# A change to a kernel

A Trainium2 kernel in Tile for eight cores. Each change is traced through the code before it is run; then its result is given, and at the end why.

## The inputs

From the reference program:

~~~python
kernel_name = 'mk_decoder_postln_d1_seqx_r8_ae8476'
~~~

The reference program's inputs, by name, type and shape, before any split over the cores:

~~~text
x: bfloat16 [16, 56, 128]
ctx_1024: bfloat16 [16, 1500, 128]
mask_1x1xSxS2_ff0: bfloat16 [1, 1, 56, 1500]
L0_attn_Wq: bfloat16 [128, 128]
L0_attn_bq: bfloat16 [128]
L0_attn_Wk: bfloat16 [128, 128]
L0_attn_bk: bfloat16 [128]
L0_attn_Wv: bfloat16 [128, 128]
L0_attn_bv: bfloat16 [128]
L0_attn_Wo: bfloat16 [128, 128]
L0_attn_bo: bfloat16 [128]
L0_attn_slopes: bfloat16 [16]
L0_xattn_Wq: bfloat16 [128, 128]
L0_xattn_bq: bfloat16 [128]
L0_xattn_Wk: bfloat16 [128, 128]
L0_xattn_bk: bfloat16 [128]
L0_xattn_Wv: bfloat16 [128, 128]
L0_xattn_bv: bfloat16 [128]
L0_xattn_Wo: bfloat16 [128, 128]
L0_xattn_bo: bfloat16 [128]
L0_ffn_shared_w1: bfloat16 [512, 128]
L0_ffn_shared_b1: bfloat16 [512]
L0_ffn_shared_w2: bfloat16 [128, 512]
L0_ffn_shared_b2: bfloat16 [128]
L0_ffn_router_w: bfloat16 [8, 128]
L0_ffn_router_b: bfloat16 [8]
L0_ffn_spec_w1: bfloat16 [8, 512, 128]
L0_ffn_spec_b1: bfloat16 [8, 512]
L0_ffn_spec_w2: bfloat16 [8, 128, 512]
L0_ffn_spec_b2: bfloat16 [8, 128]
~~~

## The kernel

This version passes the check below.

~~~python
import math
import ml_dtypes
import numpy as np
import concourse.bass as bass
import concourse.tile as tile
from concourse import mybir
BF = mybir.dt.bfloat16
F32 = mybir.dt.float32
AF = mybir.ActivationFunctionType
ALU = mybir.AluOpType
AX = mybir.AxisListType
NB = 2
Q = 56
TOK = NB * Q
D = 128
KT = 12
KP = 125
SK = 1500
NE = 8
FF = 512
REM = 12
EPS = 1e-5
GROUPS = [list(range(8))]
CORES = ("core_a", "core_b", "hbm")
def input_shard_spec():
    return {
        "x": (CORES, None, None),
        "ctx_1024": (CORES, None, None),
        "L0_ffn_spec_w1": (CORES, None, None),
        "L0_ffn_spec_w2": (CORES, None, None),
    }
def _tables():
    p = np.arange(128)
    own = ((p[:, None] % 64) // 8 == np.arange(8)[None, :]).astype(np.float32)
    kpos = np.zeros((128, 64), np.float32)
    lim = np.zeros((128, 2), np.float32)
    for base in (0, 64):
        kpos[base, :Q] = np.arange(Q) - (Q - 1)
        kpos[base + 1, :Q] = np.arange(Q)
        lim[base, 1] = 3e38
        lim[base + 1, 0] = -3e38
    m4 = ((p[:, None] % 32) // 8 == np.arange(4)[None, :]).astype(np.float32)
    eq = (p[:, None] % 64 == np.arange(Q)[None, :]).astype(np.float32)
    bt = np.concatenate([np.eye(128, dtype=np.float32), own, kpos, lim, m4, eq], axis=1)
    return bt.astype(ml_dtypes.bfloat16)
LO, HI = 1e-25, 1e20
SLOW = (3, 6, 9, 13, 16, 18)
FOLD = (2, 5, 8, 11)
COUNTS = ((2 * Q, 0, 2, SK // 2), (Q, 2, 2, 32), (128, 4, 4, 224))
def kernel(tc, ins, outs):
    nc = tc.nc
    PE, DVE, ACT, POOL, SP = nc.tensor, nc.vector, nc.scalar, nc.gpsimd, nc.sync
    ins = {k: v[tuple(slice(None) for _ in v.shape)] for k, v in ins.items()}
    out = outs[0][:, :, :]
    bt_np = _tables()
    bt_d = nc.inline_tensor(bt_np, name="bt_tab")
    NBT = bt_np.shape[1]
    with (
        tc.sbuf_pool(name="cst", bufs=1) as cst,
        tc.sbuf_pool(name="wrk", bufs=1) as wrk,
        tc.sbuf_pool(name="prob", bufs=3) as prob,
        tc.manual_schedule(),
    ):
        psA_cm = tc.psum_pool(name="psA", bufs=1)
        psA = psA_cm.__enter__()
        def bank(slot, name, dtype=F32):
            return psA.tile([128, 512] if dtype == F32 else [128, 1024], dtype, name=name, tag=f"a{slot}", bufs=1)
        bt = cst.tile([128, NBT], BF, name="bt")
        x_sb = cst.tile([TOK, D], BF, name="x_sb")
        w1 = [cst.tile([128, D], BF, name=f"w1_{i}") for i in range(4)]
        w2 = [cst.tile([128, D], BF, name=f"w2_{i}") for i in range(4)]
        ctxT = [cst.tile([128, SK], BF, name=f"ctxT{b}") for b in range(NB)]
        ctxr = cst.tile([NB * REM, D], BF, name="ctxr")
        bcol = [cst.tile([128, 1], BF, name=f"bcol{i}") for i in range(6)]
        sl = cst.tile([128, 8], BF, name="sl")
        msk = cst.tile([2 * Q, SK // 2], BF, name="msk")
        mskt = cst.tile([128, len(FOLD) * KP], BF, name="mskt")
        rtw = cst.tile([NE, D], BF, name="rtw")
        shw1 = cst.tile([128, 4, D], BF, name="shw1")
        shw2 = cst.tile([128, FF], BF, name="shw2")
        spw1 = cst.tile([128, 4, D], BF, name="spw1")
        spw2 = cst.tile([128, FF], BF, name="spw2")
        zrow = cst.tile([128, 3, D], BF, name="zrow")
        b2m = cst.tile([128, D], BF, name="b2m")
        b1r = cst.tile([128, D], BF, name="b1r")
        ones = cst.tile([128, 32], BF, name="ones")
        one0 = cst.tile([128, TOK], BF, name="one0")
        epsc = cst.tile([128, 1], F32, name="epsc")
        mhalf = cst.tile([128, 1], F32, name="mhalf")
        xT = wrk.tile([128, NB, 64], BF, name="xT")
        v1 = wrk.tile([128, 16, NB, 9], BF, name="v1")
        combp = wrk.tile([128, 128], BF, name="combp")
        warmer = cst.tile([128, 512], BF, name="warmer")
        SP.dma_start(out=x_sb[:], in_=ins["x"].rearrange("b q d -> (b q) d"))
        ACT.dma_start(out=bt[:], in_=bt_d[:, :])
        SP.dma_start(out=w1[0][:], in_=ins["L0_attn_Wq"])
        ACT.dma_start(out=w1[1][:], in_=ins["L0_attn_Wk"])
        ACT.preload_act_table_set("natural_log_exp_and_others")
        SP.dma_start(out=w1[2][:], in_=ins["L0_attn_Wv"])
        SP.dma_start(out=w2[1][:], in_=ins["L0_xattn_Wk"])
        SP.dma_start_transpose(out=ctxT[0][:, :SK - REM], in_=ins["ctx_1024"][0, :SK - REM])
        ACT.dma_start(out=w1[3][:], in_=ins["L0_attn_Wo"])
        ACT.dma_start(out=w2[2][:], in_=ins["L0_xattn_Wv"])
        SP.dma_start(out=ctxr[:], in_=ins["ctx_1024"][:, SK - REM:])
        SP.dma_start(out=w2[0][:], in_=ins["L0_xattn_Wq"])
        for h in range(2):
            SP.dma_start(out=msk[Q * h:Q * h + Q], in_=ins["mask_1x1xSxS2_ff0"][0, 0, :, SK // 2 * h:SK // 2 * (h + 1)])
        SP.dma_start(out=spw1[:], in_=ins["L0_ffn_spec_w1"][0].rearrange("(c p) d -> p c d", c=4))
        SP.dma_start(out=spw2[:], in_=ins["L0_ffn_spec_w2"][0])
        SP.dma_start_transpose(out=ctxT[1][:, :SK - REM], in_=ins["ctx_1024"][1, :SK - REM])
        SP.dma_start(out=shw1[:], in_=ins["L0_ffn_shared_w1"].rearrange("(c p) d -> p c d", c=4))
        SP.dma_start(out=shw2[:], in_=ins["L0_ffn_shared_w2"])
        SP.dma_start(out=w2[3][:], in_=ins["L0_xattn_Wo"])
        for r in range(2):
            SP.dma_start(out=mskt[64 * r:64 * r + Q].rearrange("q (t k) -> q t k", k=KP),
                         in_=ins["mask_1x1xSxS2_ff0"][0, 0].rearrange("q (t s k) -> q t s k", s=3, k=KP)[:, :, 2])
        def bias_col(i, n):
            POOL.dma_start(out=bcol[i][:], in_=ins[n].unsqueeze(1))
        for r in range(2):
            POOL.dma_start(out=sl[64 * r:64 * r + 64, :],
                           in_=ins["L0_attn_slopes"][8 * r:8 * r + 8].unsqueeze(0).to_broadcast([64, 8]))
        bias_col(0, "L0_attn_bq")
        bias_col(1, "L0_attn_bk")
        bias_col(2, "L0_attn_bv")
        bias_col(3, "L0_xattn_bk")
        DVE.memset(zrow[:], 0.0)
        POOL.dma_start(out=zrow[0:1, 0], in_=ins["L0_attn_bo"].unsqueeze(0))
        slr = cst.tile([128, 8, Q], BF, name="slr")
        lim = bt[:, 200:202]
        POOL.tensor_scalar(out=slr[:], in0=sl[:].unsqueeze(2).to_broadcast([128, 8, Q]), scalar1=lim[:, 0:1],
                           scalar2=lim[:, 1:2], op0=ALU.max, op1=ALU.min)
        bias_col(4, "L0_xattn_bq")
        bias_col(5, "L0_xattn_bv")
        DVE.memset(xT[:], 0.0)
        DVE.memset(v1[:], 0.0)
        for b in range(NB):
            DVE.memset(v1[64 * b:64 * b + Q, :, b, 8:9], 1.0)
        DVE.memset(epsc[:], EPS)
        DVE.memset(one0[:], 0.0)
        DVE.memset(one0[0:1, :], 1.0)
        DVE.memset(b1r[:], 0.0)
        DVE.memset(b2m[:], 0.0)
        DVE.memset(combp[:], 0.0)
        DVE.memset(combp[:, 8:9], 1.0)
        DVE.memset(ones[:], 1.0)
        DVE.memset(mhalf[:], -0.5)
        DVE.memset(warmer[:], 0.0)
        POOL.dma_start(out=zrow[0:1, 1], in_=ins["L0_xattn_bo"].unsqueeze(0))
        POOL.dma_start(out=b2m[0:8], in_=ins["L0_ffn_spec_b2"])
        POOL.dma_start(out=b2m[8:9], in_=ins["L0_ffn_shared_b2"].unsqueeze(0))
        POOL.dma_start(out=zrow[0:1, 2, :NE], in_=ins["L0_ffn_router_b"].unsqueeze(0))
        POOL.dma_start(out=rtw[:], in_=ins["L0_ffn_router_w"])
        POOL.dma_start(out=b1r[0:4], in_=ins["L0_ffn_shared_b1"].rearrange("(c p) -> c p", c=4))
        POOL.dma_start(out=b1r[4:36], in_=ins["L0_ffn_spec_b1"].rearrange("e (c p) -> (e c) p", c=4))
        o = 0
        ident = bt[:, o:o + 128]; o += 128
        own8 = bt[:, o:o + 8]; o += 8
        kpos = bt[:, o:o + 64]; o += 64
        lim = bt[:, o:o + 2]; o += 2
        m4 = bt[:, o:o + 4]; o += 4
        eq = bt[:, o:o + Q]; o += Q
        bv2 = cst.tile([128, TOK], BF, name="bv2")
        POOL.tensor_copy(out=bv2[:], in_=bcol[5][:].to_broadcast([128, TOK]))
        eqr = cst.tile([128, 8, Q], BF, name="eqr")
        POOL.tensor_copy(out=eqr[:], in_=eq.unsqueeze(1).to_broadcast([128, 8, Q]))
        cnt = wrk.tile([128, 8], F32, name="cnt")
        want = wrk.tile([128, 8], F32, name="want")
        raw = wrk.tile([2 * Q, 2], F32, name="raw")
        junk = wrk.tile([128, SK // 2], BF, name="junk")
        POOL.memset(cnt[:], 0.0)
        POOL.memset(want[:], 0.0)
        for p, c, n, v in COUNTS:
            POOL.memset(want[:p, c:c + n], float(v))
        band = cst.tile([128, 36, TOK], BF, name="band")
        for e in range(9):
            POOL.tensor_copy(out=band[:, 4 * e:4 * e + 4],
                             in_=ident[:, 4 * e:4 * e + 4].unsqueeze(2).to_broadcast([128, 4, TOK]))
        def ln_stats(r, name):
            st = wrk.tile([TOK, 6], F32, name=name + "_st")
            mv = wrk.tile([TOK, 2], F32, name=name + "_mv")
            DVE.bn_stats(out=st[:], in_=r)
            DVE.bn_aggr(out=mv[:], in_=st[:])
            return mv
        def rstd_act(mv, name):
            rs = wrk.tile([TOK, 1], F32, name=name + "_rs")
            lv = wrk.tile([TOK, 1], F32, name=name + "_lv")
            ACT.activation(out=lv[:], in_=mv[:, 1:2], func=AF.Ln, bias=epsc[:TOK, 0:1])
            ACT.activation(out=rs[:], in_=lv[:], func=AF.Exp, scale=-0.5)
            return rs
        def normalise(mv, rs, r, o):
            DVE.tensor_scalar(out=o, in0=r, scalar1=mv[:, 0:1], scalar2=rs[:, 0:1], op0=ALU.subtract, op1=ALU.mult)
        def w_T(slot, w, name, evict):
            pt = bank(slot, name + "_p", BF)
            PE.transpose(pt[:, :D], w[:], ident)
            t = cst.tile([128, D], BF, name=name)
            evict(t[:], pt[:, :D])
            return t[:]
        def by_dve(o, i):
            DVE.tensor_copy(out=o, in_=i)
        def by_act(o, i):
            ACT.activation(out=o, in_=i, func=AF.Copy)
        def q_scale(qps, bias, name):
            qs = wrk.tile([128, TOK], BF, name=name + "_s")
            DVE.tensor_scalar(out=qs[:], in0=qps, scalar1=bias, scalar2=1.0 / math.sqrt(8.0), op0=ALU.add, op1=ALU.mult)
            return qs
        def q_block(qs, b, name):
            t = wrk.tile([128, 8, Q], BF, name=f"{name}_{b}")
            DVE.tensor_tensor(out=t[:], in0=qs[:, Q * b:Q * b + Q].unsqueeze(1).to_broadcast([128, 8, Q]),
                              in1=own[:], op=ALU.mult)
            return t
        def warm(slot, n, w=128):
            scratch = bank(slot, "scratch")
            for _ in range(n):
                PE.matmul(scratch[:, :w], ident, warmer[:, :w], start=True, stop=True)
        own = cst.tile([128, 8, Q], BF, name="own")
        k2 = [cst.tile([128, SK], BF, name=f"k2_{b}") for b in range(NB)]
        v2 = [cst.tile([KP, KT, D], BF, name=f"v2_{b}") for b in range(NB)]
        def keys(slot, b, h, evict):
            t = bank(slot, f"pk2_{b}{h}")
            PE.matmul(t[:, :500], wk2T, ctxT[b][:, 500 * h:500 * h + 500], start=True, stop=True)
            if evict == "act":
                ACT.activation(out=k2[b][:, 500 * h:500 * h + 500], in_=t[:, :500], func=AF.Identity, bias=bcol[3][:, 0:1])
            else:
                DVE.tensor_scalar(out=k2[b][:, 500 * h:500 * h + 500], in0=t[:, :500], scalar1=bcol[3][:, 0:1],
                                  scalar2=None, op0=ALU.add)
        def values_mm(b, h, t):
            for i in range(4):
                k = 4 * h + i
                PE.matmul(t[:KP, 128 * i:128 * i + 128], ctxT[b][:, KP * k:KP * k + KP], wv2T, start=True, stop=True)
        def values_out(b, h, t):
            DVE.tensor_copy(out=v2[b][:, 4 * h:4 * h + 4].rearrange("p t d -> p (t d)"), in_=t[:KP, :])
        px = bank(0, "px", BF)
        PE.transpose(px[:, :TOK], x_sb[:], ident[:TOK, :TOK])
        DVE.tensor_copy(out=xT[:, :, :Q], in_=px[:, :TOK].rearrange("p (b q) -> p b q", b=NB))
        wqT = w_T(1, w1[0], "wqT", by_dve)
        DVE.tensor_copy(out=own[:], in_=own8.unsqueeze(2).to_broadcast([128, 8, Q]))
        wkT = w_T(2, w1[1], "wkT", by_act)
        xTf = xT[:].rearrange("p b q -> p (b q)")
        pq = bank(4, "pq")
        PE.matmul(pq[:, :128], wqT, xTf, start=True, stop=True)
        pk = bank(5, "pk")
        PE.matmul(pk[:, :128], wkT, xTf, start=True, stop=True)
        kT = wrk.tile([128, NB, 64], BF, name="kT")
        qs1 = wrk.tile([128, NB, Q], BF, name="qs1")
        DVE.tensor_scalar(out=qs1[:], in0=pq[:, :128].rearrange("p (b q) -> p b q", b=NB)[:, :, :Q], scalar1=bcol[0][:, 0:1],
                          scalar2=1.0 / math.sqrt(8.0), op0=ALU.add, op1=ALU.mult)
        ACT.activation(out=kT[:].rearrange("p b q -> p (b q)"), in_=pk[:, :128], func=AF.Identity, bias=bcol[1][:, 0:1])
        qs1f = qs1[:].rearrange("p b q -> p (b q)")
        qb1 = [q_block(qs1f, b, "qb1") for b in range(NB)]
        wvT = w_T(3, w1[2], "wvT", by_act)
        s1 = [bank(6 + r, f"s1_{r}") for r in range(2)]
        def self_scores(b):
            for r in range(2):
                PE.matmul(s1[r][64 * b:64 * b + 64, :448], kT[64 * r:64 * r + 64, b],
                          qb1[b][64 * r:64 * r + 64].rearrange("p h q -> p (h q)"), start=True, stop=False)
        self_scores(0)
        pv = bank(0, "pv")
        PE.matmul(pv[:, :D], xTf, wvT, start=True, stop=True)
        self_scores(1)
        for r in range(2):
            for b in range(NB):
                PE.matmul(s1[r][64 * b:64 * b + 64, :448], kpos[64 * r:64 * r + 64, :],
                          slr[64 * r:64 * r + 64].rearrange("p h q -> p (h q)"), start=False, stop=True)
        for b in range(NB):
            DVE.tensor_copy(out=v1[64 * b:64 * b + Q, :, b, 0:8], in_=pv[64 * b:64 * b + Q, :D].rearrange("p (h d) -> p h d", d=8))
        p1 = wrk.tile([128, 2, 8, Q], BF, name="p1")
        for r in range(2):
            ACT.activation(out=p1[:, r].rearrange("p h q -> p (h q)"), in_=s1[r][:, :448], func=AF.Exp)
        wk2T = w_T(1, w2[1], "wk2T", by_dve)
        woT = w_T(2, w1[3], "woT", by_dve)
        prx = bank(3, "prx", BF)
        PE.transpose(prx[:, :NB * REM], ctxr[:], ident[:NB * REM, :NB * REM])
        for b in range(NB):
            DVE.tensor_copy(out=ctxT[b][:, SK - REM:], in_=prx[:, REM * b:REM * b + REM])
        wv2T = w_T(4, w2[2], "wv2T", by_dve)
        wq2T = w_T(0, w2[0], "wq2T", by_dve)
        pn = bank(5, "pn")
        for r in range(2):
            for h in range(8):
                e = 8 * r + h
                PE.matmul(pn[:Q, 18 * e:18 * e + 18], p1[:, r, h], v1[:, e].rearrange("p b n -> p (b n)"), start=True, stop=True)
        pn4 = pn[:Q, :288].rearrange("p (h b n) -> p h b n", h=16, b=NB)
        rd1 = wrk.tile([Q, 16, NB], F32, name="rd1")
        DVE.reciprocal(out=rd1[:], in_=pn4[:, :, :, 8])
        on1 = wrk.tile([Q, NB, 16, 8], BF, name="on1")
        DVE.tensor_tensor(out=on1[:].rearrange("p b h d -> p h b d"), in0=pn4[:, :, :, 0:8],
                          in1=rd1[:].unsqueeze(3).to_broadcast([Q, 16, NB, 8]), op=ALU.mult)
        keys(6, 0, 0, "act")
        keys(7, 0, 1, "act")
        pot = bank(2, "pot", BF)
        for b in range(NB):
            PE.transpose(pot[:, Q * b:Q * b + Q], on1[:, b].rearrange("p h d -> p (h d)"), ident[:Q, :Q])
        oT = wrk.tile([128, TOK], BF, name="oT")
        DVE.tensor_scalar(out=oT[:], in0=pot[:, :TOK], scalar1=bcol[2][:, 0:1], scalar2=None, op0=ALU.add)
        po1 = bank(3, "po1")
        PE.matmul(po1[:TOK, :D], ident[:TOK, :TOK], x_sb[:], start=True, stop=False)
        PE.matmul(po1[:TOK, :D], one0[:], zrow[:, 0], start=False, stop=False)
        keys(1, 0, 2, "act")
        PE.matmul(po1[:TOK, :D], oT[:], woT, start=False, stop=True)
        mv1 = ln_stats(po1[:TOK, :D], "ln1")
        rs1 = rstd_act(mv1, "ln1")
        r1 = wrk.tile([TOK, D], F32, name="r1")
        DVE.tensor_copy(out=r1[:], in_=po1[:TOK, :D])
        pm = bank(4, "pm", BF)
        for t in range(KT // 2):
            PE.transpose(pm[:KP, 128 * t:128 * t + 2 * Q], msk[:, KP * t:KP * t + KP], ident[:2 * Q, :2 * Q])
        em = cst.tile([KP, 2, KT // 2, Q], BF, name="em")
        ACT.activation(out=em[:].rearrange("p a t q -> p t a q"),
                       in_=pm[:KP, :768].rearrange("p (t c) -> p t c", t=KT // 2)[:, :, :2 * Q].rearrange("p t (a q) -> p t a q", a=2),
                       func=AF.Exp)
        em = em[:].rearrange("p a t q -> p (a t) q")
        x1b = wrk.tile([TOK, D], BF, name="x1b")
        normalise(mv1, rs1, r1[:], x1b[:])
        tv = [bank(h, f"pv2_{h}") for h in range(2)]
        values_mm(0, 0, tv[0])
        values_mm(0, 1, tv[1])
        px1 = bank(3, "px1", BF)
        PE.transpose(px1[:, :TOK], x1b[:], ident[:TOK, :TOK])
        x1T = wrk.tile([128, TOK], BF, name="x1T")
        DVE.tensor_copy(out=x1T[:], in_=px1[:, :TOK])
        keys(5, 1, 0, "act")
        pq2 = bank(2, "pq2")
        PE.matmul(pq2[:, :TOK], wq2T, x1T[:], start=True, stop=True)
        qs2 = q_scale(pq2[:, :TOK], bcol[4][:, 0:1], "qb2")
        qb2 = [q_block(qs2, 0, "qb2")]
        mskc = cst.tile([128, len(FOLD) * KP], BF, name="mskc")
        for r in range(2):
            DVE.tensor_scalar(out=mskc[64 * r:64 * r + Q], in0=mskt[64 * r:64 * r + Q], scalar1=-3e38, scalar2=None, op0=ALU.max)
        keys(4, 1, 1, "act")
        warm(6, 4, 448)
        for h in range(2):
            values_out(0, h, tv[h])
        psA_cm.__exit__(None, None, None)
        class Hidden:
            def __init__(self, sfx, reuse):
                self.sfx, self.tiles = sfx, {}
                self.cm = tc.psum_pool(name="psH" + sfx, bufs=1, reuse_waits=reuse)
                self.pool = self.cm.__enter__()
            def bias(self, e):
                self.tiles[e] = self.bank(f"ph{e}")
                PE.matmul(self.tiles[e][:, :448], b1r[:], band[:, 4 * e:4 * e + 4].rearrange("p c t -> p (c t)"),
                          start=True, stop=False, skip_group_check=True)
            def bank(self, name):
                return self.pool.tile([128, 512], F32, name=name + self.sfx, tag="h", bufs=6)
            def close(self):
                self.cm.__exit__(None, None, None)
        def finish(r2, mv2, sfx, fast, hid, smalls):
            rs2 = rstd_act(mv2, "ln2" + sfx)
            ACT.preload_act_table(AF.Gelu_apprx_tanh)
            hp = hid.tiles
            def small(name, dtype=F32):
                return smalls.tile([128, 512] if dtype == F32 else [128, 1024], dtype, name=name, tag="sm", bufs=2)
            def weights(e):
                return sh_w[:] if e == 0 else all_w[:, e - 1]
            hg = {}
            accs2 = [wrk.tile([TOK, D], F32, name=f"acc{i}" + sfx) for i in range(2)]
            def expert_h(e):
                for c in range(4):
                    PE.matmul(hp[e][:, TOK * c:TOK * c + TOK], weights(e)[:, 128 * c:128 * c + 128], x2T[:, 0],
                              start=False, stop=(c == 3), skip_group_check=True)
                hg[e] = wrk.tile([128, 4, TOK], BF, name=f"hg{e}" + sfx)
                ACT.activation(out=hg[e][:].rearrange("p c t -> p (c t)"), in_=hp[e][:, :448], func=AF.Gelu_apprx_tanh)
            def expert_y(e):
                py = small(f"py{e}" + sfx) if e < 4 else hid.bank(f"py{e}")
                ys = py[:TOK, :D]
                for c in range(4):
                    PE.matmul(ys, hg[e][:, c], weights(e)[:, FF + 128 * c:FF + 128 * c + 128],
                              start=(c == 0), stop=(c == 3 and e > 0))
                if e == 0:
                    PE.matmul(ys, combT[:], b2m[:], start=False, stop=True)
                    DVE.tensor_tensor(out=accs2[1][:], in0=ys, in1=accs2[1][:], op=ALU.add)
                elif e == 2:
                    DVE.tensor_scalar(out=accs2[1][:], in0=ys, scalar1=comb[:, 1:2], scalar2=None, op0=ALU.mult)
                else:
                    if e == 8:
                        DVE.tensor_tensor(out=accs2[0][:], in0=accs2[0][:], in1=accs2[1][:], op=ALU.add)
                    a = accs2[0 if e in (1, 3, 4, 6, 8) else 1]
                    DVE.scalar_tensor_tensor(out=accm[:] if e == 8 else a[:], in0=ys, scalar=comb[:, e - 1:e],
                                             in1=x2[:] if e == 1 else a[:], op0=ALU.mult, op1=ALU.add)
            x2b = wrk.tile([TOK, D], BF, name="x2b" + sfx)
            normalise(mv2, rs2, r2, x2b[:])
            x2 = wrk.tile([TOK, D], F32, name="x2" + sfx)
            POOL.tensor_scalar(out=x2[:], in0=r2, scalar1=mv2[:, 0:1], scalar2=rs2[:, 0:1], op0=ALU.subtract, op1=ALU.mult)
            x2l = wrk.tile([TOK, D], BF, name="x2l" + sfx)
            POOL.tensor_tensor(out=x2l[:], in0=x2[:], in1=x2b[:], op=ALU.subtract)
            px2 = small("px2", BF)
            PE.transpose(px2[:, :TOK], x2b[:], ident[:TOK, :TOK])
            if fast:
                DVE.tensor_reduce(out=total[:], in_=pflag[0:1, :8], axis=AX.X, op=ALU.add)
                DVE.tensor_copy(out=flag[:], in_=total[:])
            x2T = wrk.tile([128, 2, TOK], BF, name="x2T" + sfx)
            DVE.tensor_copy(out=x2T[:, 0], in_=px2[:, :TOK])
            if fast:
                load_flag(DVE, POOL)
            expert_h(0)
            if fast:
                cc.wait_inc(recv_w, late["inc_w"], acquire=[all_w[:]])
            expert_h(1)
            px3 = small("px3", BF)
            PE.transpose(px3[:, :TOK], x2l[:], ident[:TOK, :TOK])
            DVE.tensor_copy(out=x2T[:, 1], in_=px3[:, :TOK])
            expert_h(2)
            plg = small("plg")
            PE.matmul(plg[:TOK, :NE], one0[:], zrow[:, 2, :NE], start=True, stop=False)
            for i in range(2):
                PE.matmul(plg[:TOK, :NE], x2T[:, i], rtT, start=False, stop=(i == 1))
            expert_h(3)
            lg = wrk.tile([TOK, NE], F32, name="lg" + sfx)
            DVE.tensor_copy(out=lg[:], in_=plg[:TOK, :NE])
            top = wrk.tile([TOK, 8], F32, name="top" + sfx)
            DVE.max(out=top[:], in_=lg[:])
            hm = wrk.tile([TOK, 1], F32, name="hm" + sfx)
            DVE.tensor_scalar(out=hm[:], in0=top[:, 0:1], scalar1=top[:, 1:2], scalar2=-0.5, op0=ALU.add, op1=ALU.mult)
            th = wrk.tile([TOK, NE], F32, name="th" + sfx)
            ACT.activation(out=th[:], in_=lg[:], func=AF.Tanh, bias=hm[:, 0:1])
            DVE.memset(top[:, 2:8], 3e38)
            rep = wrk.tile([TOK, NE], F32, name="rep" + sfx)
            DVE.match_replace(out=rep[:], in_to_replace=top[:], in_values=lg[:], imm_value=3e38)
            selm = wrk.tile([TOK, NE], F32, name="selm" + sfx)
            DVE.tensor_scalar(out=selm[:], in0=rep[:], scalar1=3e38, scalar2=0.5, op0=ALU.is_equal, op1=ALU.mult)
            comb = wrk.tile([TOK, NE], F32, name="comb" + sfx)
            DVE.scalar_tensor_tensor(out=comb[:], in0=th[:], scalar=1.0, in1=selm[:], op0=ALU.add, op1=ALU.mult)
            DVE.tensor_copy(out=combp[:TOK, 0:NE], in_=comb[:])
            for e in range(4, 6):
                expert_h(e)
            hid.bias(6)
            expert_h(6)
            expert_y(1)
            hid.bias(7)
            expert_h(7)
            expert_y(2)
            pct = small("pct" + sfx, BF)
            PE.transpose(pct[:, :TOK], combp[:TOK], ident[:TOK, :TOK])
            combT = wrk.tile([128, TOK], BF, name="combT" + sfx)
            DVE.tensor_copy(out=combT[:], in_=pct[:, :TOK])
            hid.bias(8)
            expert_h(8)
            expert_y(3)
            expert_y(0)
            for e in range(4, 9):
                expert_y(e)
            if fast:
                ACT.preload_act_table_set("natural_log_exp_and_others")
                load_flag(ACT, PE, SP)
            st3 = wrk.tile([TOK, 6], F32, name="st3" + sfx)
            DVE.bn_stats(out=st3[:], in_=accm[:])
            DVE.bn_aggr(out=mv3[:], in_=st3[:])
            ACT.activation(out=lv3[:], in_=mv3[:, 1:2], func=AF.Ln, bias=epsc[:TOK, 0:1])
            ACT.activation(out=rs3[:], in_=lv3[:], func=AF.Exp, scale=-0.5)
            hid.close()
        def project(po, xb, xl, un, ready):
            PE.matmul(po[:TOK, :D], one0[:], zrow[:, 1], start=True, stop=False)
            PE.matmul(po[:TOK, :D], bv2[:], wo2T, start=False, stop=False)
            for t in (xb, xl):
                PE.matmul(po[:TOK, :D], ident[:TOK, :TOK], t[:], start=False, stop=False)
            ready()
            for j in range(4):
                PE.matmul(po[:TOK, :D], un[:, j].rearrange("p b q -> p (b q)"), w2m[:, j], start=False, stop=(j == 3))
        psM_cm = tc.psum_pool(name="psM", bufs=1, reuse_waits="tile")
        psM = psM_cm.__enter__()
        psS_cm = tc.psum_pool(name="psS", bufs=1, reuse_waits="tile")
        psS = psS_cm.__enter__()
        un2 = wrk.tile([128, 4, NB, Q], BF, name="un2")
        NS = NB * KT
        probs, accs = {}, {}
        def scores(i):
            b, t = i // KT, i % KT
            s2 = psS.tile([128, 2, 512], F32, name=f"s2_{i}", tag="sc", bufs=3)
            for r in range(2):
                if t in FOLD:
                    f = FOLD.index(t)
                    PE.matmul(s2[:KP, r, :448], mskc[64 * r:64 * r + Q, KP * f:KP * f + KP],
                              eqr[64 * r:64 * r + Q].rearrange("p h q -> p (h q)"), start=True, stop=False)
            for r in range(2):
                PE.matmul(s2[:KP, r, :448], k2[b][64 * r:64 * r + 64, KP * t:KP * t + KP],
                          qb2[b][64 * r:64 * r + 64].rearrange("p h q -> p (h q)"), start=t not in FOLD, stop=True)
            p2 = prob.tile([KP, 2, 448], BF, name="p2", bufs=6)
            ACT.activation(out=p2[:], in_=s2[:KP, :, :448], func=AF.Exp)
            probs[i] = p2
        def masked(i):
            t = i % KT
            if t in FOLD:
                return
            p3 = prob.tile([KP, 2, 448], BF, name="p3", bufs=7)
            eng = POOL if i in SLOW else DVE
            eng.tensor_tensor(out=p3[:].rearrange("p r (h q) -> p (r h) q", q=Q),
                              in0=probs[i][:].rearrange("p r (h q) -> p (r h) q", q=Q),
                              in1=em[:, t].unsqueeze(1).to_broadcast([KP, 16, Q]), op=ALU.mult)
            probs[i] = p3
        done = {0: 0, 1: 0}
        def pv_tile(i):
            b, t = i // KT, i % KT
            if done[b] == 0:
                accs[b] = psM.tile([128, 512], F32, name=f"a2_{b}", tag="sm", bufs=2)
            acc, p = accs[b], probs.pop(i)
            for k in range(2):
                for g in range(4):
                    cs = slice((g % 2) * 224, (g % 2) * 224 + 224)
                    lhs = v2[b][:, t, 32 * g:32 * g + 32] if k == 0 else ones[:KP, :32]
                    PE.matmul(acc[32 * g:32 * g + 32, 224 * k:224 * k + 224], lhs, p[:, g // 2, cs],
                              start=(done[b] == 0 and k == 0), stop=(done[b] == KT - 1), skip_group_check=True)
            done[b] += 1
        own_w = cst.tile([128, 2 * FF], BF, name="own_w")
        sh_w = cst.tile([128, 2 * FF], BF, name="sh_w")
        all_w = cst.tile([128, NE, 2 * FF], BF, name="all_w")
        ally = wrk.tile([TOK, 8, D], BF, name="ally")
        yb = wrk.tile([TOK, D], BF, name="yb")
        accm = wrk.tile([TOK, D], F32, name="accm")
        mv3 = wrk.tile([TOK, 2], F32, name="mv3")
        rs3 = wrk.tile([TOK, 1], F32, name="rs3")
        lv3 = wrk.tile([TOK, 1], F32, name="lv3")
        DVE.tensor_copy(out=all_w[0:1, 0, 0:1], in_=ctxT[0][0:1, 0:1])
        DVE.tensor_copy(out=all_w[0:1, 0, 0:1], in_=ctxT[1][0:1, 0:1])
        cc_cm = tc.collective(replica_groups=GROUPS, shared_outs=[all_w[:], ally[:]], sems=2)
        cc = cc_cm.__enter__()
        recv_w, recv_y = cc.sems
        late = {}
        def spare(name, dtype=F32):
            return psM.tile([128, 512] if dtype == F32 else [128, 1024], dtype, name=name, tag="sm", bufs=2)
        def expert_T(a, c2, dst, nm):
            pt = spare("pt_" + nm, BF)
            for c in range(4):
                PE.transpose(pt[:, 128 * c:128 * c + 128], a[:, c], ident)
                PE.transpose(pt[:, FF + 128 * c:FF + 128 * c + 128], c2[:, 128 * c:128 * c + 128], ident)
            DVE.tensor_copy(out=dst[:], in_=pt[:])
        def late_values(b, h):
            t = spare(f"pvl_{b}{h}")
            values_mm(b, h, t)
            values_out(b, h, t)
        def late_keys(b, h):
            t = spare(f"pkl_{b}{h}")
            PE.matmul(t[:, :500], wk2T, ctxT[b][:, 500 * h:500 * h + 500], start=True, stop=True)
            DVE.tensor_scalar(out=k2[b][:, 500 * h:500 * h + 500], in0=t[:, :500], scalar1=bcol[3][:, 0:1],
                              scalar2=None, op0=ALU.add)
        def small_weights():
            pt = spare("pt_w", BF)
            PE.transpose(pt[:, :NE], rtw[:], ident[:NE, :NE])
            PE.transpose(pt[:, 128:256], w2[3][:], ident)
            late["w"] = t = cst.tile([128, 256], BF, name="rt_wo2")
            DVE.tensor_copy(out=t[:, :NE], in_=pt[:, :NE])
            DVE.tensor_copy(out=t[:, 128:], in_=pt[:, 128:256])
            m4f = cst.tile([128, 4], F32, name="m4f")
            DVE.tensor_copy(out=m4f[:], in_=m4)
            late["wm"] = w2m = cst.tile([128, 4, D], BF, name="w2m")
            for j in range(4):
                POOL.tensor_scalar(out=w2m[:, j], in0=t[:, 128:], scalar1=m4f[:, j:j + 1], scalar2=1.0,
                                   op0=ALU.mult, op1=ALU.mult)
        def count(eng, x, v, op, o):
            p, w = x.shape
            eng.tensor_scalar(out=junk[:p, :w], in0=x, scalar1=v, scalar2=None, op0=op, op1=ALU.add, accum_out=o)
        def check_mask(i):
            v, op, o = ((20.0, ALU.is_le, cnt[:2 * Q, 0:1]), (-40.0, ALU.is_ge, raw[:, 0:1]),
                        (-1000.0, ALU.is_le, raw[:, 1:2]))[i]
            count(DVE, msk[:], v, op, o)
            if i == 2:
                POOL.tensor_tensor(out=cnt[:2 * Q, 1:2], in0=raw[:, 0:1], in1=raw[:, 1:2], op=ALU.add)
        def check_rows(eng, c, rd):
            p = rd.shape[0]
            count(eng, rd, HI, ALU.is_le, cnt[:p, c:c + 1])
            count(eng, rd, LO, ALU.is_ge, cnt[:p, c + 1:c + 2])
        off = wrk.tile([128, 8], BF, name="off")
        flag = wrk.tile([1, 1], mybir.dt.int32, name="flag")
        total = wrk.tile([1, 1], F32, name="total")
        def after(i):
            if i == 0:
                late_values(0, 2)
            elif i == 1:
                late_keys(1, 2)
            elif i == 6:
                expert_T(spw1, spw2, own_w, "sp")
                late["inc_w"] = cc.remote_dma_broadcast_einops(all_w[:], own_w[:], remote_sem=recv_w,
                                                               repeat="R p f -> S p R f")
            elif i == 4:
                qb2.append(q_block(qs2, 1, "qb2"))
            elif i in (5, 7, 9):
                late_values(1, (i - 5) // 2)
            elif i == 11:
                small_weights()
            elif i == 12:
                expert_T(shw1, shw2, sh_w, "sh")
            elif i == 17:
                late["x1"] = x1 = wrk.tile([TOK, D], F32, name="x1")
                POOL.tensor_scalar(out=x1[:], in0=r1[:], scalar1=mv1[:, 0:1], scalar2=rs1[:, 0:1],
                                   op0=ALU.subtract, op1=ALU.mult)
                late["x1l"] = x1l = wrk.tile([TOK, D], BF, name="x1l")
                POOL.tensor_tensor(out=x1l[:], in0=x1[:], in1=x1b[:], op=ALU.subtract)
                check_rows(DVE, 2, rd1[:].rearrange("p h b -> p (h b)"))
                check_mask(2)
            elif i in (8, 14):
                check_mask(int(i == 14))
            elif i == 20:
                check_rows(DVE, 4, rd2[0][:])
        rd2 = [wrk.tile([128, 224], F32, name=f"rd2_{b}") for b in range(NB)]
        def scale_rows(b):
            DVE.tensor_tensor(out=un2[:, :, b], in0=accs[b][:, 0:224].rearrange("p (j q) -> p j q", j=4),
                              in1=rd2[b][:].rearrange("p (j q) -> p j q", j=4), op=ALU.mult)
        waiting = []
        scores(0)
        scores(1)
        scores(2)
        for i in range(NS):
            if 0 < i and i + 2 < NS:
                scores(i + 2)
            after(i)
            masked(i)
            waiting.append(i)
            if i % 2 == 1:
                for j in [j for j in waiting if j + (5 if j in SLOW else 2) <= i]:
                    pv_tile(j)
                    waiting.remove(j)
            if 16 <= i < 20:
                c = i - 16
                DVE.reciprocal(out=rd2[0][:, 56 * c:56 * c + 56], in_=accs[0][:, 224 + 56 * c:224 + 56 * c + 56])
                if i == 19:
                    scale_rows(0)
        psS_cm.__exit__(None, None, None)
        hid = Hidden("", "tile")
        assert waiting == [NS - 2, NS - 1], waiting
        pv_tile(NS - 2)
        pv_tile(NS - 1)
        for e in range(3):
            hid.bias(e)
        ld2 = wrk.tile([128, 224], F32, name="ld2")
        ACT.activation(out=ld2[:], in_=accs[1][:, 224:448], func=AF.Ln)
        ACT.activation(out=rd2[1][:], in_=ld2[:], func=AF.Exp, scale=-1.0)
        po2 = psM.tile([128, 512], F32, name="po2", tag="sm", bufs=2)
        wo2T, rtT, w2m = late["w"][:, 128:], late["w"][:, :NE], late["wm"]
        project(po2, x1b, late["x1l"], un2, lambda: scale_rows(1))
        check_rows(DVE, 6, rd2[1][:])
        for e in range(3, 6):
            hid.bias(e)
        scratch = psM.tile([128, 512], F32, name="scratch2", tag="sm", bufs=2)
        for _ in range(2):
            PE.matmul(scratch[:, :448], ident, warmer[:, :448], start=True, stop=True)
        mv2 = ln_stats(po2[:TOK, :D], "ln2")
        r2 = wrk.tile([TOK, D], F32, name="r2")
        DVE.tensor_copy(out=r2[:], in_=po2[:TOK, :D])
        DVE.tensor_tensor(out=off[:], in0=cnt[:], in1=want[:], op=ALU.not_equal)
        pflag = psM.tile([128, 512], F32, name="pflag", tag="sm", bufs=2)
        PE.matmul(pflag[:32, :8], ones[:, :32], off[:], start=True, stop=True)
        def with_maximum():
            psB_cm = tc.psum_pool(name="psB", bufs=8)
            psB = psB_cm.__enter__()
            def pb(name, dtype=F32):
                return psB.tile([128, 512] if dtype == F32 else [128, 1024], dtype, name=name, tag="b", bufs=8)
            mskf = wrk.tile([128, SK], BF, name="mskf")
            identf = wrk.tile([128, 128], F32, name="identf")
            DVE.tensor_copy(out=identf[:], in_=ident)
            rows = wrk.tile([128, 128], BF, name="rows")
            DVE.memset(rows[:], 0.0)
            shift = wrk.tile([128, NB, 896], BF, name="shift")
            DVE.memset(shift[:], 0.0)
            for r in range(2):
                DVE.memset(rows[64 * r:64 * r + 3], 1.0)
                SP.dma_start(out=mskf[64 * r:64 * r + Q], in_=ins["mask_1x1xSxS2_ff0"][0, 0])
                DVE.tensor_scalar(out=mskf[64 * r:64 * r + Q], in0=mskf[64 * r:64 * r + Q], scalar1=-3e38,
                                  scalar2=None, op0=ALU.max)
            def set_shift(mx, p, parts, nm):
                pt = [pb(f"pt{nm}{i}") for i in range(2)]
                for j in range(7):
                    PE.transpose(pt[j // 4][:, 128 * (j % 4):128 * (j % 4) + p], mx[:, 128 * j:128 * j + 128], identf[:p, :p])
                for b, (lo, hi) in parts.items():
                    m7 = wrk.tile([128, 7], F32, name=f"m7{nm}{b}")
                    for i, n in ((0, 4), (1, 3)):
                        DVE.tensor_reduce(out=m7[:, 4 * i:4 * i + n], axis=AX.X, op=ALU.max,
                                          in_=pt[i][:, :].rearrange("p (j k) -> p j k", k=128)[:, :n, lo:hi])
                    DVE.tensor_scalar(out=m7[:], in0=m7[:], scalar1=-1.0, scalar2=None, op0=ALU.mult)
                    pieces = wrk.tile([128, 3, 7], BF, name=f"pieces{nm}{b}")
                    for i in range(3):
                        DVE.tensor_copy(out=pieces[:, i], in_=m7[:])
                        if i < 2:
                            DVE.tensor_tensor(out=m7[:], in0=m7[:], in1=pieces[:, i], op=ALU.subtract)
                    pr = pb(f"pr{nm}{b}", BF)
                    PE.transpose(pr[:21, :128], pieces[:].rearrange("p i j -> p (i j)"), ident)
                    flat = wrk.tile([21, 128], BF, name=f"flat{nm}{b}")
                    DVE.tensor_copy(out=flat[:], in_=pr[:21, :128])
                    hop = nc.dram_tensor(f"hop_{nm}{b}", [3, 896], BF)
                    SP.dma_start(out=hop[:, :].rearrange("i (j k) -> (i j) k", j=7), in_=flat[:])
                    for r in range(2):
                        SP.dma_start(out=shift[64 * r:64 * r + 3, b], in_=hop[:, :])
            def self_f(name, last):
                s = [pb(f"{name}{r}") for r in range(2)]
                for r in range(2):
                    for b in range(NB):
                        PE.matmul(s[r][64 * b:64 * b + 64, :448], kT[64 * r:64 * r + 64, b],
                                  qb1[b][64 * r:64 * r + 64].rearrange("p h q -> p (h q)"), start=True, stop=False)
                        PE.matmul(s[r][64 * b:64 * b + 64, :448], kpos[64 * r:64 * r + 64, :],
                                  slr[64 * r:64 * r + 64].rearrange("p h q -> p (h q)"), start=False, stop=not last)
                        if last:
                            PE.matmul(s[r][64 * b:64 * b + 64, :448], rows[64 * r:64 * r + 64, :64],
                                      shift[64 * r:64 * r + 64, b, 448 * r:448 * r + 448], start=False, stop=True)
                return s
            s = self_f("sa", False)
            mxs = wrk.tile([128, 2, 448], F32, name="mxs")
            for r in range(2):
                DVE.tensor_copy(out=mxs[:, r], in_=s[r][:, :448])
            set_shift(mxs[:].rearrange("p r c -> p (r c)"), 128, {b: (64 * b, 64 * b + Q) for b in range(NB)}, "s")
            s = self_f("sb", True)
            pf = wrk.tile([128, 2, 8, Q], BF, name="pf")
            for r in range(2):
                ACT.activation(out=pf[:, r].rearrange("p h q -> p (h q)"), in_=s[r][:, :448], func=AF.Exp)
            pn = pb("pnf")
            for e in range(16):
                PE.matmul(pn[:Q, 18 * e:18 * e + 18], pf[:, e // 8, e % 8], v1[:, e].rearrange("p b n -> p (b n)"),
                          start=True, stop=True)
            pn4 = pn[:Q, :288].rearrange("p (h b n) -> p h b n", h=16, b=NB)
            rdf = wrk.tile([Q, 16, NB], F32, name="rdf")
            DVE.reciprocal(out=rdf[:], in_=pn4[:, :, :, 8])
            onf = wrk.tile([Q, NB, 16, 8], BF, name="onf")
            DVE.tensor_tensor(out=onf[:].rearrange("p b h d -> p h b d"), in0=pn4[:, :, :, 0:8],
                              in1=rdf[:].unsqueeze(3).to_broadcast([Q, 16, NB, 8]), op=ALU.mult)
            pot = pb("potf", BF)
            for b in range(NB):
                PE.transpose(pot[:, Q * b:Q * b + Q], onf[:, b].rearrange("p h d -> p (h d)"), ident[:Q, :Q])
            oTf = wrk.tile([128, TOK], BF, name="oTf")
            DVE.tensor_scalar(out=oTf[:], in0=pot[:, :TOK], scalar1=bcol[2][:, 0:1], scalar2=None, op0=ALU.add)
            po = pb("pof")
            PE.matmul(po[:TOK, :D], ident[:TOK, :TOK], x_sb[:], start=True, stop=False)
            PE.matmul(po[:TOK, :D], one0[:], zrow[:, 0], start=False, stop=False)
            PE.matmul(po[:TOK, :D], oTf[:], woT, start=False, stop=True)
            mv = ln_stats(po[:TOK, :D], "ln1f")
            rs = rstd_act(mv, "ln1f")
            xb, xl = (wrk.tile([TOK, D], BF, name=n) for n in ("x1bf", "x1lf"))
            xf = wrk.tile([TOK, D], F32, name="x1f")
            normalise(mv, rs, po[:TOK, :D], xb[:])
            normalise(mv, rs, po[:TOK, :D], xf[:])
            DVE.tensor_tensor(out=xl[:], in0=xf[:], in1=xb[:], op=ALU.subtract)
            pxf = pb("pxf", BF)
            PE.transpose(pxf[:, :TOK], xb[:], ident[:TOK, :TOK])
            xTf = wrk.tile([128, TOK], BF, name="xTf")
            DVE.tensor_copy(out=xTf[:], in_=pxf[:, :TOK])
            pqf = pb("pqf")
            PE.matmul(pqf[:, :TOK], wq2T, xTf[:], start=True, stop=True)
            qsf = q_scale(pqf[:, :TOK], bcol[4][:, 0:1], "qf")
            qbf = [q_block(qsf, b, "qbf") for b in range(NB)]
            unf = wrk.tile([128, 4, NB, Q], BF, name="unf")
            def cross_f(b, t, r, last):
                s = pb(f"sc{b}{t}{r}{last}")
                PE.matmul(s[:KP, :448], k2[b][64 * r:64 * r + 64, KP * t:KP * t + KP],
                          qbf[b][64 * r:64 * r + 64].rearrange("p h q -> p (h q)"), start=True, stop=False)
                PE.matmul(s[:KP, :448], mskf[64 * r:64 * r + Q, KP * t:KP * t + KP],
                          eqr[64 * r:64 * r + Q].rearrange("p h q -> p (h q)"), start=False, stop=not last)
                if last:
                    PE.matmul(s[:KP, :448], rows[64 * r:64 * r + 64, :KP],
                              shift[64 * r:64 * r + 64, b, 448 * r:448 * r + 448], start=False, stop=True)
                return s
            for b in range(NB):
                mx = wrk.tile([KP, 2, 448], F32, name=f"mx{b}")
                for t in range(KT):
                    for r in range(2):
                        s = cross_f(b, t, r, False)
                        if t == 0:
                            DVE.tensor_copy(out=mx[:, r], in_=s[:KP, :448])
                        else:
                            DVE.tensor_tensor(out=mx[:, r], in0=s[:KP, :448], in1=mx[:, r], op=ALU.max)
                set_shift(mx[:].rearrange("p r c -> p (r c)"), KP, {b: (0, KP)}, "c")
                acc = pb(f"accf{b}")
                for t in range(KT):
                    pc = prob.tile([KP, 2, 448], BF, name="pcf", bufs=2)
                    for r in range(2):
                        s = cross_f(b, t, r, True)
                        ACT.activation(out=pc[:, r], in_=s[:KP, :448], func=AF.Exp)
                    for i in range(2):
                        for g in range(4):
                            cs = slice((g % 2) * 224, (g % 2) * 224 + 224)
                            lhs = v2[b][:, t, 32 * g:32 * g + 32] if i == 0 else ones[:KP, :32]
                            PE.matmul(acc[32 * g:32 * g + 32, 224 * i:224 * i + 224], lhs, pc[:, g // 2, cs],
                                      start=(t == 0 and i == 0), stop=(t == KT - 1), skip_group_check=True)
                rdc = wrk.tile([128, 224], F32, name=f"rdc{b}")
                DVE.reciprocal(out=rdc[:], in_=acc[:, 224:448])
                DVE.tensor_tensor(out=unf[:, :, b], in0=acc[:, 0:224].rearrange("p (j q) -> p j q", j=4),
                                  in1=rdc[:].rearrange("p (j q) -> p j q", j=4), op=ALU.mult)
            po2f = pb("po2f")
            project(po2f, xb, xl, unf, lambda: None)
            r2f = wrk.tile([TOK, D], F32, name="r2f")
            DVE.tensor_copy(out=r2f[:], in_=po2f[:TOK, :D])
            psB_cm.__exit__(None, None, None)
            psL_cm = tc.psum_pool(name="psL", bufs=1)
            psL = psL_cm.__enter__()
            hid_f = Hidden("_f", "pool")
            for e in range(6):
                hid_f.bias(e)
            finish(r2f[:], ln_stats(r2f[:], "ln2f"), "_f", False, hid_f, psL)
            psL_cm.__exit__(None, None, None)
        regs = nc.alloc_registers("bad")
        def load_flag(*engines):
            for e in engines:
                e.reg_load(regs[e.engine], flag[0:1, 0:1])
        finish(r2[:], mv2, "", True, hid, psM)
        psM_cm.__exit__(None, None, None)
        bad = nc.snap(regs, donate=True, min_val=0, max_val=1024)
        with tc.If(bad > 0):
            with_maximum()
        normalise(mv3, rs3, accm[:], yb[:])
        inc_y = cc.remote_dma_broadcast_einops(ally[:], yb[:], remote_sem=recv_y, repeat="R p f -> S p R f")
        cc.wait_inc(recv_y, inc_y, acquire=[ally[:]])
        cc_cm.__exit__(None, None, None)
        SP.dma_start(out=out.rearrange("b q d -> (b q) d").rearrange("(r t) d -> t r d", r=8), in_=ally[:])
~~~

## The check

Each version is built for the chip and then run in the instruction-level simulator with its race detector on. The run must end, and the outputs must be finite and agree with the reference within bounds. A version can fail by a data race, a semaphore race, a deadlock, NaN or inf, wrong values, a read of memory that it has not written, or a refusal by the build. The simulator fills memory that was never written with NaN and refuses most reads of bytes that still belong to an earlier tile. Tile gives a tile its slot at its first write; tiles of one tag take their slots in the order in which the code first writes them, while other ready work may be reordered; a deadlock over slots is found when the kernel is built.

## Change 1, to the kernel above

~~~diff
--- before.py
+++ after.py
@@ -361,7 +361,7 @@
                 hg[e] = wrk.tile([128, 4, TOK], BF, name=f"hg{e}" + sfx)
                 ACT.activation(out=hg[e][:].rearrange("p c t -> p (c t)"), in_=hp[e][:, :448], func=AF.Gelu_apprx_tanh)
             def expert_y(e):
-                py = small(f"py{e}" + sfx) if e < 4 else hid.bank(f"py{e}")
+                py = small(f"py{e}" + sfx) if e in (1, 2) else hid.bank(f"py{e}")
                 ys = py[:TOK, :D]
                 for c in range(4):
                     PE.matmul(ys, hg[e][:, c], weights(e)[:, FF + 128 * c:FF + 128 * c + 128],
@@ -374,7 +374,7 @@
                 else:
                     if e == 8:
                         DVE.tensor_tensor(out=accs2[0][:], in0=accs2[0][:], in1=accs2[1][:], op=ALU.add)
-                    a = accs2[0 if e in (1, 3, 4, 6, 8) else 1]
+                    a = accs2[0 if e in (1, 3, 5, 6, 8) else 1]
                     DVE.scalar_tensor_tensor(out=accm[:] if e == 8 else a[:], in0=ys, scalar=comb[:, e - 1:e],
                                              in1=x2[:] if e == 1 else a[:], op0=ALU.mult, op1=ALU.add)
             x2b = wrk.tile([TOK, D], BF, name="x2b" + sfx)
@@ -426,18 +426,16 @@
             hid.bias(6)
             expert_h(6)
             expert_y(1)
+            expert_y(2)
             hid.bias(7)
             expert_h(7)
-            expert_y(2)
             pct = small("pct" + sfx, BF)
             PE.transpose(pct[:, :TOK], combp[:TOK], ident[:TOK, :TOK])
             combT = wrk.tile([128, TOK], BF, name="combT" + sfx)
             DVE.tensor_copy(out=combT[:], in_=pct[:, :TOK])
             hid.bias(8)
             expert_h(8)
-            expert_y(3)
-            expert_y(0)
-            for e in range(4, 9):
+            for e in (3, 4, 5, 0, 6, 7, 8):
                 expert_y(e)
             if fast:
                 ACT.preload_act_table_set("natural_log_exp_and_others")
@@ -561,35 +559,33 @@
         off = wrk.tile([128, 8], BF, name="off")
         flag = wrk.tile([1, 1], mybir.dt.int32, name="flag")
         total = wrk.tile([1, 1], F32, name="total")
-        def after(i):
-            if i == 0:
-                late_values(0, 2)
-            elif i == 1:
-                late_keys(1, 2)
-            elif i == 6:
-                expert_T(spw1, spw2, own_w, "sp")
-                late["inc_w"] = cc.remote_dma_broadcast_einops(all_w[:], own_w[:], remote_sem=recv_w,
-                                                               repeat="R p f -> S p R f")
-            elif i == 4:
-                qb2.append(q_block(qs2, 1, "qb2"))
-            elif i in (5, 7, 9):
-                late_values(1, (i - 5) // 2)
-            elif i == 11:
-                small_weights()
-            elif i == 12:
-                expert_T(shw1, shw2, sh_w, "sh")
-            elif i == 17:
-                late["x1"] = x1 = wrk.tile([TOK, D], F32, name="x1")
-                POOL.tensor_scalar(out=x1[:], in0=r1[:], scalar1=mv1[:, 0:1], scalar2=rs1[:, 0:1],
-                                   op0=ALU.subtract, op1=ALU.mult)
-                late["x1l"] = x1l = wrk.tile([TOK, D], BF, name="x1l")
-                POOL.tensor_tensor(out=x1l[:], in0=x1[:], in1=x1b[:], op=ALU.subtract)
-                check_rows(DVE, 2, rd1[:].rearrange("p h b -> p (h b)"))
-                check_mask(2)
-            elif i in (8, 14):
-                check_mask(int(i == 14))
-            elif i == 20:
-                check_rows(DVE, 4, rd2[0][:])
+        def share():
+            expert_T(spw1, spw2, own_w, "sp")
+            late["inc_w"] = cc.remote_dma_broadcast_einops(all_w[:], own_w[:], remote_sem=recv_w,
+                                                           repeat="R p f -> S p R f")
+        def residual():
+            x1 = wrk.tile([TOK, D], F32, name="x1")
+            POOL.tensor_scalar(out=x1[:], in0=r1[:], scalar1=mv1[:, 0:1], scalar2=rs1[:, 0:1],
+                               op0=ALU.subtract, op1=ALU.mult)
+            late["x1l"] = x1l = wrk.tile([TOK, D], BF, name="x1l")
+            POOL.tensor_tensor(out=x1l[:], in0=x1[:], in1=x1b[:], op=ALU.subtract)
+        def inverse(c):
+            DVE.reciprocal(out=rd2[0][:, 56 * c:56 * c + 56], in_=accs[0][:, 224 + 56 * c:224 + 56 * c + 56])
+        beside = {
+            2: [share],
+            3: [lambda: check_mask(0)],
+            5: [lambda: late_values(0, 2)],
+            6: [lambda: qb2.append(q_block(qs2, 1, "qb2")), lambda: check_mask(1)],
+            8: [lambda: late_values(1, 0)],
+            9: [lambda: expert_T(shw1, shw2, sh_w, "sh")],
+            11: [lambda: late_values(1, 1)],
+            13: [lambda: late_values(1, 2)],
+            14: [small_weights, lambda: check_mask(2)],
+            16: [lambda: late_keys(1, 2), lambda: inverse(0)],
+            17: [residual, lambda: check_rows(DVE, 2, rd1[:].rearrange("p h b -> p (h b)")), lambda: inverse(1)],
+            18: [lambda: inverse(2)],
+            20: [lambda: inverse(3), lambda: scale_rows(0)],
+        }
         rd2 = [wrk.tile([128, 224], F32, name=f"rd2_{b}") for b in range(NB)]
         def scale_rows(b):
             DVE.tensor_tensor(out=un2[:, :, b], in0=accs[b][:, 0:224].rearrange("p (j q) -> p j q", j=4),
@@ -601,18 +597,14 @@
         for i in range(NS):
             if 0 < i and i + 2 < NS:
                 scores(i + 2)
-            after(i)
+            for f in beside.get(i, ()):
+                f()
             masked(i)
             waiting.append(i)
             if i % 2 == 1:
                 for j in [j for j in waiting if j + (5 if j in SLOW else 2) <= i]:
                     pv_tile(j)
                     waiting.remove(j)
-            if 16 <= i < 20:
-                c = i - 16
-                DVE.reciprocal(out=rd2[0][:, 56 * c:56 * c + 56], in_=accs[0][:, 224 + 56 * c:224 + 56 * c + 56])
-                if i == 19:
-                    scale_rows(0)
         psS_cm.__exit__(None, None, None)
         hid = Hidden("", "tile")
         assert waiting == [NS - 2, NS - 1], waiting
@@ -620,6 +612,7 @@
         pv_tile(NS - 1)
         for e in range(3):
             hid.bias(e)
+        check_rows(DVE, 4, rd2[0][:])
         ld2 = wrk.tile([128, 224], F32, name="ld2")
         ACT.activation(out=ld2[:], in_=accs[1][:, 224:448], func=AF.Ln)
         ACT.activation(out=rd2[1][:], in_=ld2[:], func=AF.Exp, scale=-1.0)
~~~

### Trace

1. Hunks in order.
 - Hunk 1: `py` comes from `small` (psM, tag "sm", 2 slots) only for e in (1, 2); the rest use `hid.bank` (tag "h", 6 slots).
 - Hunk 2: expert 4 moves to `accs2[1]`, expert 5 to `accs2[0]`.
 - Hunk 3: `expert_y(2)` moves before `hid.bias(7)`; the tail order becomes 3, 4, 5, 0, 6, 7, 8.
 - Hunk 4: `after(i)` becomes the table `beside`. It moves the "sm" spares (`pt_sp`, `pvl_*`, `pt_sh`, `pt_w`, `pkl_12`), the mask checks, `qb2[1]`, the reciprocals of `accs[0]` and `scale_rows(0)`.
 - Hunk 5: the loop calls `beside` and drops the reciprocal block.
 - Hunk 6: `check_rows(DVE, 4, rd2[0][:])` moves after the loop.

2. Hunk 1, banks. psM has 2 banks and psH 6, making 8. Tag "h" takes ph0 to ph5, then ph6, ph7, ph8, py3, py4, py5, py0, py6, py7, py8. ph6 needs a slot freed by the Gelu read of ph0; `hid.bias(6)` stands after `expert_h(5)`, so that read is already issued. py3 needs a slot freed by an earlier Gelu, likewise issued. py6 onward needs freed ph or py tiles, each read by an ACT or DVE instruction written earlier. Names with `sfx` stay distinct. No cycle here.

3. Hunk 2, arithmetic. e=1: acc0 = y1·c + x2. e=2: acc1 = y2·c. e=3 and e=5 add into acc0, e=4 into acc1. e=0 adds `ys` into `accs2[1]`, initialised by e=2. e=6 goes to acc0 and e=7 to acc1. e=8 first adds acc1 to acc0, then writes `accm`. Every expert is counted once, and the first use of each accumulator precedes the later ones.

4. Hunk 3, "sm" order in `finish`: px2, px3, plg, py1, py2, pct. px3 is read by the `x2T[:, 1]` copy and plg by `lg`, both written before `expert_y(1)`. py2 may need plg's slot, which `lg` releases. pct needs the slot of py1, released by the e=1 DVE instruction issued just before. `combT` is written before `expert_y(0)`. Closed by that order.

5. Hunk 4, which operands arrive in time? v2[0] columns 8 to 11 are written at i=5; pv_tile(8) runs at i=11 (8+2 ≤ 11). `qb2[1]` is appended at i=6; `scores(12)` is called at i=10. v2[1] thirds come at i=8, 11 and 13; pv_tile(12) runs at i=15. `late_keys(1, 2)` at i=16 writes k2[1] columns 1000 to 1499, first read by `scores(20)` (t=8, 125·8=1000) at i=18. In program order each writer precedes its reader. `raw` is filled by checks 0..2 at i=3, 6, 14: check 1 and 2 write columns 0 and 1, and the POOL add follows check 2.

6. `share` at i=2: `pt_sp` is 2 KiB, one bank. `own_w` is written by DVE from it, then the broadcast names `own_w` and `recv_w`, whose wait `late["inc_w"]` stands later in `finish`. The transposes into ctxT are finished before the collective opens, because the two DVE copies into `all_w` read ctxT[0] and ctxT[1]. That keeps the transposes apart from the remote writes, a combination the Trainium skill's page "Debugging Trainium Hangs" warns of as a DMA hang.

7. Now the "sm" slots over the loop, two in all.
 - i=2: `pt_sp` takes one, released by the copy to `own_w`.
 - i=3: j=0 and 1 qualify, so `accs[0] = psM.tile(..., tag="sm", bufs=2)` takes one, S0. It stays held until its last reader.
 - i=5 pvl_02, i=8 pvl_10, i=9 pt_sh, i=11 pvl_11, i=13 pvl_12, i=14 pt_w each take S1 in turn, and each is read by DVE copies beside it.
 - i=15: j=12 (12+2 ≤ 15, not in SLOW) makes pv_tile(12) allocate `a2_1`, which takes S1. It stays held until the readers `ld2` and `scale_rows(1)` after the loop.

8. i=16: is a slot free for `pkl_12`? `late_keys(1, 2)` calls `spare`, tag "sm", and PE writes it first with `PE.matmul(t[:, :500], wk2T, ...)`. S1 is held by `a2_1`, whose remaining pv_tile calls for b=1 come later. S0 is held by `a2_0`, whose readers are `inverse(0)` at 16 (after `late_keys` in the same list), `inverse(1)` at 17, `inverse(2)` at 18, `inverse(3)` and `scale_rows(0)` at 20. So the matmul must wait for `scale_rows(0)`.

9. Can DVE reach `scale_rows(0)`? The context has `tc.manual_schedule()`, so the written order on an engine is taken as kept. On DVE the next instruction from `late_keys` is the `tensor_scalar` that evicts `pkl_12` into k2[1]; all four inverses and `scale_rows(0)` are written behind it. That eviction waits for the PE matmul, which waits for S0, which waits for the DVE instructions behind the eviction. The skill's PSUM page calls the VectorE queue strict FIFO, so nothing on DVE overtakes. The cycle closes.

10. Could reordering by the builder break it? All pv_tile calls for b=0 are issued by i=15 (the slow j=9 needs 14 ≤ 15; j=11 went at i=13), so the reciprocals do not themselves depend on `pkl_12`. A free scheduler could lift them ahead of the eviction. The manual schedule speaks against that. The earlier layout agrees: it wrote no spare between the first write of `a2_1` at i=15 and `scale_rows(0)` at i=19.

11. Remaining places. `scale_rows(0)` at i=20 follows `inverse(3)` in its list, and the moved `check_rows(DVE, 4, ...)` only reads rd2[0] and writes `cnt` columns 4 and 5 before `off` is formed. `scale_rows` and `rd2` are bound before the loop calls the lambdas. `late["x1"]` has no reader left. These hold.

12. Weighing: arithmetic, names, operand timing and the expert tail hold. The one fault is the third "sm" tile wanted at i=16 while both accumulators are live, with the releasing reads behind its own eviction on DVE. It does not depend on timing if order is kept, so the build should report a slot deadlock; only a reordering builder would let the version pass.

Verdict before the run: it deadlocks (chance of passing: 8 in 100).

### Result

The version deadlocked.

~~~text
concourse.bass_interp.DeadlockException: Deadlock detected!
Tile pkl_12_716 (needed by I-717, InstMatmult from kernel.py::530) is waiting for a slot of tag 'sm' of pool 'psM' (bufs=2); all of that tag's slots are held by a2_0_469, a2_1_702.
If the tiles on a line above must be live at the same time, raise bufs= for their tag or give some of them another tag.
Core 0, ins I-718, InstTensorScalarPtr from kernel.py::531 deadlocked waiting for instruction I-717, InstMatmult from kernel.py::530 to complete in instruction I-718
Core 0, ins I-719, InstReciprocal from kernel.py::573 deadlocked waiting for instruction I-718, InstTensorScalarPtr from kernel.py::531 to start in instruction I-719
Core 0, ins I-723, InstMatmult from kernel.py::473 deadlocked waiting for instruction I-717, InstMatmult from kernel.py::530 to start in instruction I-723
Core 0, ins I-724, InstMatmult from kernel.py::473 deadlocked waiting for instruction I-723, InstMatmult from kernel.py::473 to start in instruction I-724
Core 0, ins I-726, InstActivation from kernel.py::476 deadlocked waiting for instruction I-724, InstMatmult from kernel.py::473 to complete in instruction I-726
Core 0, ins I-726, InstActivation from kernel.py::476 deadlocked waiting for instruction I-723, InstMatmult from kernel.py::473 to complete in instruction I-726
Core 0, ins I-731, InstTensorScalarPtr from kernel.py::548 deadlocked waiting for instruction I-719, InstReciprocal from kernel.py::573 to start in instruction I-731
Core 0, ins I-732, InstTensorScalarPtr from kernel.py::548 deadlocked waiting for instruction I-731, InstTensorScalarPtr from kernel.py::548 to complete in instruction I-732
Core 0, ins I-733, InstReciprocal from kernel.py::573 deadlocked waiting for instruction I-732, InstTensorScalarPtr from kernel.py::548 to start in instruction I-733
Core 0, ins I-733, InstReciprocal from kernel.py::573 deadlocked waiting for ins
~~~

## Trying a fix

Steps 8 and 9 found this fault: pkl_12_716 is the `late_keys(1, 2)` tile, a2_0_469 and a2_1_702 are the two accumulators, I-717 is its matmul, I-718 its eviction, and I-719 is `inverse(0)`, held behind that eviction. The spare can precede `a2_1`.

~~~diff
--- before.py
+++ after.py
@@ -582,5 +582,6 @@
             13: [lambda: late_values(1, 2)],
             14: [small_weights, lambda: check_mask(2)],
-            16: [lambda: late_keys(1, 2), lambda: inverse(0)],
+            15: [lambda: late_keys(1, 2)],
+            16: [lambda: inverse(0)],
             17: [residual, lambda: check_rows(DVE, 2, rd1[:].rearrange("p h b -> p (h b)")), lambda: inverse(1)],
             18: [lambda: inverse(2)],
~~~

At i=15 the callbacks run before `pv_tile(12)`, so `pkl_12` takes the slot that `pt_w` leaves and its DVE eviction frees it for `a2_1`. Between then and `scale_rows(0)` no further "sm" tile is written. The keys still precede `scores(20)` at i=18, and the tile count stays at two. A second fault in the reordered expert tail could have been hidden, but its slot order and sums recount cleanly. Chance of passing: 90 in 100.

The patched version passed the check.

The run confirms that `late_keys(1, 2)` at i=15, before `pv_tile(12)`, removes the cycle, and the check found no second fault behind it; the patched version was not run on a chip. The patch cures the fault. It gives up only the placement of that call at i=16. The code shows other free places, such as i=4, while `a2_1` is still unwritten.

## Why change 1 failed

The deciding rule comes from the code and the message: tag "sm" has two slots, and DVE keeps its written order, so a tile's eviction cannot wait for a slot that only later DVE reads release. Before the change, `late_keys(1, 2)` stood at i=1, ahead of both accumulators, and no spare came between the first write of `a2_1` and `scale_rows(0)`.

On a chip. The build stops while the instructions are being ordered, so no program exists and nothing reaches a chip.

The trace in hindsight. Steps 7 to 9 decided it, and they hold. Two phrases are false. The first is in step 5, "`raw` is filled by checks 0..2"; `check_mask(0)` writes `cnt[:2 * Q, 0:1]`, and only checks 1 and 2 write `raw`, as the same sentence goes on to say. The second is in step 11, where the moved `check_rows` "only reads rd2[0] and writes `cnt` columns 4 and 5": `count` also writes `junk[:p, :w]` as its `out=`. Every `count` call is on DVE, so the failure does not turn on it.

Step 10's doubt about reordering is settled: the first reciprocal waits for the eviction to start. Step 9 took that order from `tc.manual_schedule()` without printed proof.

Step 6 rests on how the collective makes peers ready, which is not printed; the DVE copies order this core's accesses only. The deadlock message does not settle it. The patched version, with `share` still at i=2, passed the check, but the check as printed does not name the DMA hang of that step, so the pass does not settle it for a chip. The trace named no second fault, and the patched version showed none.

To carry over. When a scratch tile is moved within a loop, list which tiles of its tag are live at the new place. Then check whether the reads that would free a slot are written, on their own engine, behind anything that waits for the scratch tile, such as its eviction here.
